# A change to a kernel

A Trainium2 kernel in raw Bass. Each change is traced through the code before it is run; then its result is given, and at the end why.

## The inputs

From the reference program:

~~~python
kernel_name = 'mk_flamingo_gated_d2_seqx_r8_71bb53'
~~~

The reference program's inputs, by name, type and shape:

~~~text
x: float32 [16, 64, 512]
ctx_1024: float32 [16, 64, 128]
_lenS2: int32 [16]
mask_SxS2_ff0: float32 [64, 64]
g_xattn: float32 [2]
g_ffn: float32 [2]
L0_xattn_L_sy: float32 [64, 64]
L0_xattn_L_gy_w: float32 [64, 128]
L0_xattn_L_gy_b: float32 [64]
L0_xattn_L_yy_w: float32 [512, 64]
L0_xattn_L_yy_b: float32 [512]
L0_xattn_L_ys: float32 [256, 512]
L0_xattn_L_ss: float32 [256, 64]
L0_xattn_L_gs_w: float32 [256, 128]
L0_xattn_L_gs_b: float32 [256]
L0_xattn_Wa_s: float32 [64, 64]
L0_xattn_Wa_h: float32 [64, 128]
L0_xattn_ba: float32 [64]
L0_xattn_conv_w: float32 [10, 1, 101]
L0_xattn_Wa_f: float32 [64, 10]
L0_xattn_va: float32 [64]
L0_ffn_gate_w: float32 [16, 512]
L0_ffn_bias: float32 [16]
L0_ffn_Wg: float32 [16, 256, 512]
L0_ffn_Wu: float32 [16, 256, 512]
L0_ffn_Wd: float32 [16, 512, 256]
L0_ffn_Sg: float32 [256, 512]
L0_ffn_Su: float32 [256, 512]
L0_ffn_Sd: float32 [512, 256]
L1_ffn_gate_w: float32 [16, 512]
L1_ffn_w_gate_up: float32 [16, 256, 512]
L1_ffn_w_down: float32 [16, 512, 128]
L1_ffn_shared_w_gate_up: float32 [1024, 512]
L1_ffn_shared_w_down: float32 [512, 512]
~~~

## The kernel

This version passes the check below. Parts that the changes do not touch are left out, as marked.

~~~python
from contextlib import ExitStack
import numpy as np
import concourse.bass as bass
from concourse import mybir
ALU = mybir.AluOpType
ACT = mybir.ActivationFunctionType
AX = mybir.AxisListType
F32 = mybir.dt.float32
F16 = mybir.dt.float16
BF16 = mybir.dt.bfloat16
I32 = mybir.dt.int32
U32 = mybir.dt.uint32
P = 128
B, L, H = 16, 64, 512
T, D, HS = 64, 128, 64
A, FCH, KW = 64, 10, 101
NTOK = B * L
NT = NTOK // P
HC = H // P
PAD = 13
KWP = KW + 2 * PAD
NU = T // 2
E = 16
G, R, HD = 8, 4, 16
EPS = 1e-5
PSCALE = 1024.0
class Moe:
    def __init__(self, tag, inter, top, shared):
        self.tag, self.I, self.K, self.shared = tag, inter, top, shared
        self.IC = inter // P
        self.NB = NTOK * top // P + E - 1
        assert self.NB % 4 == 3
class Turn:
    def __init__(self, j, c):
        self.j, self.c = j, c
        self.par, self.slot = c % 2, c % 4
        self.n = 4 * j + c
        self.h = 2 * j + c // 2
        self.q = j + c // 4
    def next(self, d=1):
        return Turn(self.j, self.c + d)
MOES = [Moe("f0", 256, 4, 1), Moe("f1", 128, 2, 2)]
NEG = -1e30
def constants():
    p = np.arange(P)
    cols = {
        "ident": np.eye(P),
        "dmask": (p[:, None] // B == np.arange(8)[None, :]),
        "bsel": (p[:, None] % B == np.arange(B)[None, :]),
        "bdmask": (p[:, None] // T == np.arange(B)[None, :] // 8),
        "tcount": np.broadcast_to(np.arange(T)[None, :], (P, T)),
        "half": np.full((P, 2 * NT), -0.5),
        "ones": np.ones((P, P)),
        "before": (p[:, None] < p[None, :]),
        "iota": np.broadcast_to(p[None, :], (P, P)),
        "prow": p[:, None],
        "tri": np.broadcast_to((np.arange(E)[None, :] < np.arange(E)[:, None]).reshape(1, E * E), (P, E * E)),
        "gmask": 0.25 * (p[:, None] // HD == np.arange(G)[None, :]),
        "vmask": (p[:, None] // T == (np.arange(P)[None, :] // HD) % 2),
    }
    where, parts, at = {}, [], 0
    for name, c in cols.items():
        c = np.asarray(c, np.float32)
        where[name] = (at, c.shape[1])
        parts.append(c)
        at += c.shape[1]
    return np.ascontiguousarray(np.concatenate(parts, 1)), where
def build(nc, a, out, stage):
    _, where = constants()
    with ExitStack() as ctx:
        def sb(name, shape, dt=F32):
            return ctx.enter_context(nc.sbuf_tensor(name, shape, dt))
        def ps(name, shape=(P, 512)):
            return ctx.enter_context(nc.psum_tensor(name, list(shape), F32))
        def sem(name):
            return ctx.enter_context(nc.semaphore(name))
        bank = [ps(f"bank{i}") for i in range(8)]
        const = sb("const", [P, sum(n for _, n in where.values())])
        def cn(name, rows=P):
            at, n = where[name]
            return const[0:rows, at:at + n]
        ident = cn("ident")
        xres = sb("xres", [P, NT, H])
        hid = sb("hid", [P, NT, H])
# ... lines 85 to 103 left out
        wafT = sb("wafT", [FCH, A])
        va2 = sb("va2", [P, 2])
        lgyT = sb("lgyT", [D, HS])
        lsyT = sb("lsyT", [HS, HS])
# ... lines 108 to 110 left out
        region = sb("region", [P, 3 * 4096])
        tr_f = region[:, 4096:8192]
        toep_w = region[:, 0:4096]
        toepA = toep_w[:, 0:2048].bitcast(BF16)
        toepB = toep_w[:, 2048:4096].bitcast(BF16)
        ctx3 = sb("ctx3", [P, 3, 8 * D], BF16)
        ctxr = sb("ctxr", [P, 8 * D])
        comb_d = nc.dram_tensor("comb_d", [P + T, A], F32).ap()
        enc = sb("enc", [P, NU * B])
        pre = region[0:HS, 8192:12288].rearrange("p (l g b) -> p l g b", l=L, g=4)
        ghist = sb("ghist", [D, L, B])
        shist = sb("shist", [HS, L + 1, B])
        prebuf = sb("prebuf", [HS, 4, B])
        s2 = sb("s2", [HS, B])
        c2 = sb("c2", [HS, B])
        al2 = sb("al2", [P, 2, B], F16)
        alr = sb("alr", [P, B])
        alr2 = sb("alr2", [P, B])
        encloc = sb("encloc", [P, NU * B])
        pact = sb("pact", [P, NU * B])
        th = sb("th", [P, NU * B])
        xexp = sb("xexp", [P, 4, 8, 2])
        nmax = sb("nmax", [B, 1])
        psum_e = sb("psum_e", [B, 1])
        prob = sb("prob", [B, T])
        rinv = sb("rinv", [B, 1])
        pn = sb("pn", [P, 2 * T])
        ae = sb("ae", [P, 2, B], F16)
        gT = sb("gT", [D, B])
        tg = sb("tg", [HS, 4, B])
        la = sb("la", [HS, B])
        lb = sb("lb", [HS, B])
        tc = sb("tc", [HS, B])
        yg = sb("yg", [HS + 1, NTOK])
        gw = sb("gw", [P, 2, HC, E])
        bias0 = sb("bias0", [P, E])
        wbuf1 = [region[:, i * 3072:i * 3072 + 2048].rearrange("p (c n) -> p c n", c=HC) for i in range(4)]
        wbuf2 = [region[:, i * 3072 + 2048:(i + 1) * 3072].rearrange("p (c n) -> p c n", c=2) for i in range(4)]
        xg = [sb(f"xg{i}", [P, H]) for i in range(2)]
        xgT = [sb(f"xgT{i}", [P, HC, P]) for i in range(2)]
# ... lines 151 to 155 left out
        NYG = 8
        yrow = [hidT[:, i // 2, (i % 2) * H:(i % 2 + 1) * H] for i in range(NYG)]
        NBM = MOES[0].NB
        KM = MOES[0].K
# ... lines 160 to 192 left out
        tli = sb("tli", [P, NBM], I32)
        halfg = sb("halfg", [P, 4])
        hd = [nc.dram_tensor(f"hid_d{m}", [NTOK, H], F32).ap() for m in range(2)]
        yd = [nc.dram_tensor(f"y_d{m}", [mo.NB * P, H], F32).ap() for m, mo in enumerate(MOES)]
        amask = sb("amask", [P, T])
        ctxD = sb("ctxD", [P, B, D])
        qb = [sb(f"qb{i}", [P, R * L]) for i in range(2)]
        kb = [sb(f"kb{i}", [P, G, T]) for i in range(2)]
        vb = [sb(f"vb{i}", [P, P]) for i in range(2)]
        sm = [sb(f"sm{i}", [P, G, T]) for i in range(2)]
        amax = [sb(f"amax{i}", [P, G]) for i in range(2)]
        ap_ = [encloc, pact]
        aT = [x[:, :].rearrange("p (c t) -> p c t", c=4) for x in (enc, th)]
        arec = [sb(f"arec{i}", [P, P]) for i in range(2)]
        attT = region[:, 8192:12288].rearrange("p (r t) -> p r t", r=R)
        LOC2 = [bank[0], bank[7]]
        LOC, SW, E8, EB, AT, GT, RG = bank[0], bank[1], bank[2], bank[3], bank[4], bank[5], bank[6]
        names = """x_in w_in dchain achain  rstd_rdy hid_rdy tr_rdy tr_used pre_mm pre_used toep_mm comb_rdy comb_st toep_in toep_hi toep_rest ctx_hi ctx_rest
        enc_mm enc_used w_ready init_rdy loc_rdy sw_rdy pact_rdy th_rdy e8_rdy x_rdy eb_rdy nmax_rdy p_rdy r_rdy at_rdy ae_rdy
        alT_rdy gt_rdy gT_rdy rg_rdy tg_rdy c2_rdy tc_rdy s_rdy prebuf_rdy ghist_rdy shist_rdy pb_free
        yg_mm yg_rdy y_mm x1_rdy out_done stat_rdy
        qkv_rdy as_mm  smx_rdy am_rdy aexp_rdy at_mm aT_rdy ao_mm ao_used attb_mm att_x""".split()
        for mo in MOES:
            names += [f"{mo.tag}_{n}" for n in """hid_st logit_mm  act_done exp_in route_oh pos_mm  hot_rdy hot_mm
            list_rdy eb_rdy w_in0 w_in1 w_in2 w_in3 xg_in0 xg_in1 xt_mm xt_rdy h_mm th_rdy  z_rdy zt_mm zt_rdy o_mm ob_rdy ob_st0 ob_st1
            sw_in sh_mm sh_th sh_z sh_zt sh_ztr sh_o sh_x yg_in0 yg_in1 yg_in2 yg_in3 yg_in4 yg_in5 yg_in6 yg_in7 yg_used""".split()]
        s = {n: sem(n) for n in names}
        block = ctx.enter_context(nc.Block())
        WLOADS = [(const[:, :], a["const"]), (ctxT[:, :, :], a["ctxT"]), (ctxP[:, :, :], a["ctxP"]), (lens_i[:, :], a["lens"]),
                  (lys[:, :, :], a["lysT"]), (lss[:, :], a["lssT"]), (lgs[:, :], a["lgsT"]), (gsb[:, :], a["gsb"]),
                  (wasT[:, 0, :], a["wasT"]), (wasT[:, 1, :], a["wasT"]), (wahT[:, :], a["wahT"]), (bacol[0:A, :], a["ba"]),
                  (bacol[A:P, :], a["ba"]), (wafT[:, :], a["wafT"]),
                  (lgyT[:, :], a["lgyT"]), (lsyT[:, :], a["lsyT"]), (gyb[:, :], a["gyb"]), (yyT[:, :], a["yyT"]),
                  (gates_g[:, :], a["gg"]), (gw[:, :, :, :], a["gw"]), (bias0[:, :], a["bias0"]),
                  (amask[0:T, :], a["amask"]), (amask[T:P, :], a["amask"]),
                  (ctxD[0:T, :, :], a["ctxD"]), (ctxD[T:P, :, :], a["ctxD"])]
        NW = len(WLOADS) + 3
        @block.sync
        def _(sp):
            for i in range(NT):
                sp.dma_start(xres[:, i, :], a["x"][i * P:(i + 1) * P, :]).then_inc(s["x_in"], 16)
            for dst, src in WLOADS:
                sp.dma_start(dst, src).then_inc(s["w_in"], 16)
            sp.wait_ge(s["init_rdy"], 1)
            sp.dma_start(convp[:, PAD:PAD + KW], a["convw"]).then_inc(s["w_in"], 16)
            sp.dma_start(va2[0:A, 1:2], a["va"]).then_inc(s["w_in"], 16)
            sp.dma_start(va2[A:P, 0:1], a["va"]).then_inc(s["w_in"], 16)
            sp.wait_ge(s["comb_rdy"], 1)
            sp.dma_start(comb_d[0:KWP, :], comb[0:KWP, :]).then_inc(s["comb_st"], 16)
            sp.wait_ge(s["comb_st"], 16)
            windows = bass.AP(comb_d.tensor, 0, [[A, T], [1, T * A]])
            for half in range(2):
                sp.dma_start(tr_f[half * T:(half + 1) * T, :], windows).then_inc(s["toep_in"], 16)
            def mixture(m):
                mo = MOES[m]
                q = lambda n: s[f"{mo.tag}_{n}"]
                for h in range(mo.shared):
                    if m == 0:
                        sp.wait_ge(s["loc_rdy"], 2 * L + 1)
                    else:
                        sp.wait_ge(s["f0_o_mm"], 4 + MOES[0].NB)
                    sp.dma_start(wbuf1[h][:, :, :], a[f"s1_{m}"][h]).then_inc(q("sw_in"), 16)
                    sp.dma_start(wbuf2[h][:, :, :], a[f"s2_{m}"][h]).then_inc(q("sw_in"), 16)
                for i in range(NT):
                    sp.wait_ge(s["hid_rdy"], (2 * m + 1) * NT + i + 1)
                    sp.dma_start(hd[m][i * P:(i + 1) * P, :], hid[:, i, :]).then_inc(q("hid_st"), 16)
                sp.wait_ge(q("eb_rdy"), 1)
                sp.wait_ge(q("sh_o"), NT * mo.shared)
                def weights(b):
                    sp.wait_ge(q("o_mm"), b.n + 1)
                    e = sp.value_load(ebi[0:1, bass.ds(b.n, 1)], min_val=0, max_val=E - 1)
                    sp.dma_start(wbuf1[b.slot][:, :, 0:2 * mo.I], a[f"w1_{m}"][bass.ds(e, 1)].rearrange("x p c n -> (x p) c n")).then_inc(q(f"w_in{b.slot}"), 16)
                    sp.dma_start(wbuf2[b.slot][:, 0:mo.IC, :], a[f"w2_{m}"][bass.ds(e, 1)].rearrange("x p c n -> (x p) c n")).then_inc(q(f"w_in{b.slot}"), 16)
                def store(b):
                    sp.wait_ge(q("ob_rdy"), b.n + 2)
                    sp.dma_start(yd[m][bass.ds(b.n * P, P), :], ob[b.par][:, :]).then_inc(q(f"ob_st{b.par}"), 16)
                def step(b, more=True):
                    if more:
                        weights(b.next(3))
                    store(b)
                for c_ in range(3):
                    weights(Turn(0, c_))
                step(Turn(0, 0))
                with sp.Fori(0, (mo.NB - 7) // 4) as j:
                    for c_ in range(1, 5):
                        step(Turn(j, c_))
# ... lines 279 to 282 left out
            for i in range(NT):
                sp.wait_ge(s["f1_yg_used"], MOES[1].K * (i + 1))
                sp.dma_start(out[i * P:(i + 1) * P, :], xres[:, i, :]).then_inc(s["out_done"], 16)
            sp.wait_ge(s["out_done"], 16 * NT)
        @block.vector
        def _(v):
            ch = [0]
            def link(ins):
                ch[0] += 1
                ins.then_inc(s["dchain"], 1)
                v.wait_ge(s["dchain"], ch[0])
            v.memset(convp[:, :], 0.0)
            link(v.memset(va2[:, :], 0.0))
            v.memset(s2[:, :], 0.0)
            v.memset(c2[:, :], 0.0)
            v.memset(al2[:, :, :], 0.0)
            v.memset(pn[:, :], 0.0)
            link(v.memset(yg[HS:HS + 1, :], 1.0))
            v.memset(prebuf[:, 0, 0:1], 0.0).then_inc(s["init_rdy"], 1)
            v.memset(alr[:, :], 0.0).then_inc(s["alT_rdy"], 1)
            v.memset(alr2[:, :], 0.0).then_inc(s["s_rdy"], 1)
            def layernorm_stats():
                for i in range(NT):
                    ins = v.bn_stats(stats[:, i, :], xres[:, i, :])
                link(ins)
                for i in range(NT):
                    ins = v.bn_aggr(mv[:, i, :], stats[:, i, :])
                link(ins)
                v.tensor_scalar(vareps[:, :], mv[:, :, 1], EPS, None, ALU.add).then_inc(s["stat_rdy"], 1)
            def layernorm_apply(n):
                v.wait_ge(s["rstd_rdy"], n)
                if n >= 3:
                    v.wait_ge(s["f0_hid_st"], 16 * NT)
                for i in range(NT):
                    src, dst = xres[:, i, :], hid[:, i, :]
                    if n == 3:
                        src = src.rearrange("p (g r d) -> p g r d", g=G, r=R)
                        dst = dst.rearrange("p (r g d) -> p g r d", g=G, r=R)
                    v.tensor_scalar(dst, src, mv[:, i, 0:1], rstd[:, i:i + 1], ALU.subtract,
                                    ALU.mult).then_inc(s["hid_rdy"], 1)
            def transposed(n):
                for i in range(NT):
                    v.wait_ge(s["tr_rdy"], (n - 1) * NT + i + 1)
                    src = bank[i % 2][:, :].rearrange("p (c t) -> p c t", c=HC)
                    if n == 3:
                        dst = hidT[:, :, :].rearrange("p c t -> p (c t)").rearrange(
                            "p (b c l) -> p c l b", b=B, c=HC)[:, :, i * 8:(i + 1) * 8, :]
                        for c in range(HC):
                            ins = v.tensor_copy(dst[:, c], src[:, c].rearrange("p (l b) -> p l b", b=B))
                        ins.then_inc(s["tr_used"], 1)
                    else:
                        v.tensor_copy(hidT[:, :, i * P:(i + 1) * P], src).then_inc(s["tr_used"], 1)
# ... lines 335 to 345 left out
            link(v.memset(nmax[:, :], 0.0))
            v.tensor_scalar(maskb[:, :], cn("tcount", B), lens_f[:, 0:1], NEG, ALU.is_ge, ALU.mult).then_inc(s["w_ready"], 1)
            for n in range(8):
                g, hf = n // 2, n % 2
                v.wait_ge(s["pre_mm"], n + 1)
                v.tensor_scalar(pre[:, hf * 32:(hf + 1) * 32, g, :],
                                bank[n % 2][0:HS, :].rearrange("p (l b) -> p l b", b=B), gsb[:, g:g + 1],
                                2.0 if g == 2 else 1.0, ALU.add, ALU.mult).then_inc(s["pre_used"], 1)
            v.wait_ge(s["enc_mm"], 1)
            v.tensor_scalar(enc[:, :], bank[2][:, :], bacol[:, 0:1], None, ALU.add).then_inc(s["enc_used"], 1)
            v.wait_ge(s["toep_mm"], 1)
            v.tensor_scalar(comb[0:KWP, :], bank[3][0:KWP, 0:A], 1.0 / PSCALE, None, ALU.mult).then_inc(s["comb_rdy"], 1)
            cflat = ctxP[:, :, :].rearrange("p j d -> p (j d)")
            v.tensor_scalar(cflat, cflat, 1.0 / PSCALE, None, ALU.mult).then_inc(s["ctx_rest"], 1)
            v.wait_ge(s["ctx_hi"], 1)
            v.tensor_tensor(ctxr[:, :], cflat, ctx3[:, 0, :], ALU.subtract).then_inc(s["ctx_rest"], 1)
            v.wait_ge(s["ctx_hi"], 2)
            v.tensor_tensor(ctx3[:, 2, :], ctxr[:, :], ctx3[:, 1, :], ALU.subtract).then_inc(s["ctx_rest"], 1)
            v.wait_ge(s["toep_hi"], 1)
            v.tensor_tensor(tr_f[T:P, :], tr_f[T:P, :], toepA[T:P, :], ALU.subtract).then_inc(s["toep_rest"], 1)
            v.wait_ge(s["toep_hi"], 2)
            v.tensor_tensor(toepB[T:P, :], tr_f[T:P, :], toepA[T:P, :], ALU.subtract).then_inc(s["toep_rest"], 1)
            base = ch[0]
            PER = 6
            with v.Fori(0, L) as l:
                k = [0]
                def clink(ins):
                    k[0] += 1
                    ins.then_inc(s["dchain"], 1)
                    v.wait_ge(s["dchain"], base + l * PER + k[0])
                for half in range(2):
                    v.wait_ge(s["loc_rdy"], 2 * l + half + 1)
                    sl = slice(half * 256, (half + 1) * 256)
                    clink(v.tensor_tensor(encloc[:, sl], enc[:, sl], LOC2[half][:, 0:256], ALU.add))
                    if half == 0:
                        v.wait_ge(s["sw_rdy"], l + 1)
                    for c in (2 * half, 2 * half + 1):
                        sl = slice(c * P, (c + 1) * P)
                        v.tensor_tensor(pact[:, sl].rearrange("p (u b) -> p u b", b=B),
                                        encloc[:, sl].rearrange("p (u b) -> p u b", b=B),
                                        SW[:, 0:B].unsqueeze(1).broadcast_to([P, 8, B]), ALU.add).then_inc(s["pact_rdy"], 1)
                v.wait_ge(s["e8_rdy"], l + 1)
                v.tensor_tensor(xexp[:, :, :, :],
                                E8[:, 0:8].rearrange("p (c t) -> p c t", c=4).unsqueeze(2).broadcast_to([P, 4, 8, 2]),
                                cn("dmask").unsqueeze(1).unsqueeze(3).broadcast_to([P, 4, 8, 2]),
                                ALU.mult).then_inc(s["x_rdy"], 1)
                v.wait_ge(s["eb_rdy"], l + 1)
                v.tensor_reduce(nmax[:, :], EB[0:B, 0:T], AX.X, ALU.max, negate=True).then_inc(s["nmax_rdy"], 1)
                v.wait_ge(s["p_rdy"], l + 1)
                clink(v.reciprocal(rinv[:, :], psum_e[:, :]))
                v.tensor_scalar(pn[0:B, :].rearrange("p (r t) -> p r t", r=2), prob[:, :].unsqueeze(1).broadcast_to([B, 2, T]),
                                rinv[:, 0:1], PSCALE, ALU.mult, ALU.mult).then_inc(s["r_rdy"], 1)
                v.wait_ge(s["at_rdy"], l + 1)
                clink(v.tensor_copy(al2[:, 0, :], AT[:, 0:B]))
                clink(v.tensor_tensor(al2[:, 1, :], AT[:, 0:B], al2[:, 0, :], ALU.subtract))
                v.tensor_tensor(ae[:, :, :], al2[:, :, :], cn("bdmask").unsqueeze(1).broadcast_to([P, 2, B]),
                                ALU.mult).then_inc(s["ae_rdy"], 1)
                v.wait_ge(s["gt_rdy"], l + 1)
                v.wait_ge(s["ghist_rdy"], l + 1)
                v.tensor_reduce(gT[:, :], GT[:, 0:2 * B].rearrange("p (s b) -> p b s", s=2), AX.X,
                                ALU.add).then_inc(s["gT_rdy"], 1)
                v.wait_ge(s["tg_rdy"], l + 1)
                v.scalar_tensor_tensor(la[:, :], tg[:, 0, :], 1.0, tg[:, 2, :], ALU.add, ALU.mult)
                clink(v.scalar_tensor_tensor(lb[:, :], tg[:, 1, :], 1.0, c2[:, :], ALU.add, ALU.mult))
                v.scalar_tensor_tensor(c2[:, :], lb[:, :], 0.5, la[:, :], ALU.mult, ALU.add).then_inc(s["c2_rdy"], 1)
                v.wait_ge(s["tc_rdy"], l + 1)
                v.wait_ge(s["shist_rdy"], l + 1)
                v.scalar_tensor_tensor(s2[:, :], tg[:, 3, :], 1.0, tc[:, :], ALU.add, ALU.mult).then_inc(s["s_rdy"], 1)
                assert k[0] == PER
            ch[0] += L * PER
            for i in range(NT):
                v.wait_ge(s["y_mm"], i + 1)
# ... lines 418 to 422 left out
            def route(m):
                mo = MOES[m]
                K, NB, NK = mo.K, mo.NB, NT * mo.K
                q = lambda n: s[f"{mo.tag}_{n}"]
                g_ffn = gates_g[:, 2 + m:3 + m]
                if m == 0:
                    v.wait_ge(q("act_done"), 1)
                    link(v.tensor_scalar(sc2[:, :, :], sc[:, :, :], 0.5, 0.5, ALU.mult, ALU.add))
                    link(v.tensor_tensor(sc[:, :, :], sc2[:, :, :], bias0[:, :].unsqueeze(1).broadcast_to([P, NT, E]),
                                         ALU.add))
                else:
                    v.wait_ge(q("logit_mm"), 1)
                    lg = bank[6][:, 0:NT * E].rearrange("p (i e) -> p i e", e=E)
                    link(v.tensor_reduce(smax[:, :], lg, AX.X, ALU.max))
                    v.tensor_tensor(sc2[:, :, :], lg, smax[:, :].unsqueeze(2).broadcast_to([P, NT, E]),
                                    ALU.subtract).then_inc(q("exp_in"), 1)
                    v.wait_ge(q("act_done"), 1)
                    link(v.tensor_reduce(wsum[:, :], sc[:, :, :], AX.X, ALU.add))
                    link(v.reciprocal(winv[:, :], wsum[:, :]))
                    link(v.tensor_tensor(sc[:, :, :], sc[:, :, :], winv[:, :].unsqueeze(2).broadcast_to([P, NT, E]), ALU.mult))
                for i in range(NT):
                    ins = v.max(top8[:, i, :], sc[:, i, :])
# ... lines 445 to 449 left out
                oh = onehot[:, 0:NK, :]
                link(v.tensor_tensor(oh, cn("iota")[:, 0:E].unsqueeze(1).broadcast_to([P, NK, E]),
                                     idxf[:, 0:NK].unsqueeze(2).broadcast_to([P, NK, E]), ALU.is_equal))
                v.tensor_reduce(msum[:, :, :], oh.rearrange("p (i k) e -> p i e k", k=K), AX.X,
                                ALU.add).then_inc(q("route_oh"), 1)
# ... lines 455 to 458 left out
                link(v.tensor_scalar(winv[:, :], winv[:, :], g_ffn, None, ALU.mult))
                link(v.tensor_tensor(wk[:, :, 0:K], top8[:, :, 0:K], winv[:, :].unsqueeze(2).broadcast_to([P, NT, K]), ALU.mult))
                pos = bank[7][:, 0:NT * E].rearrange("p (i e) -> p i e", e=E)
                tot = bank[7][:, NT * E:2 * NT * E].rearrange("p (i e) -> p i e", e=E)
# ... lines 463 to 469 left out
                link(v.tensor_copy(nblk[:, :], nblk_j[:, :]))
                link(v.tensor_tensor(trib[:, :, :], nblk[:, :].unsqueeze(1).broadcast_to([P, E, E]),
                                     cn("tri").rearrange("p (a b) -> p a b", a=E), ALU.mult))
                link(v.tensor_reduce(bstart[:, :], trib[:, :, :], AX.X, ALU.add))
                link(v.tensor_tensor(bend[:, :], bstart[:, :], nblk[:, :], ALU.add))
                link(v.tensor_tensor(ecmp[:, 0:NB, :], bend[:, :].unsqueeze(1).broadcast_to([P, NB, E]),
                                     cn("iota")[:, 0:NB].unsqueeze(2).broadcast_to([P, NB, E]), ALU.is_le))
                link(v.tensor_reduce(ebf[:, 0:NB], ecmp[:, 0:NB, :], AX.X, ALU.add))
                v.tensor_scalar(ebi[:, 0:NB], ebf[:, 0:NB], float(E - 1), None, ALU.min).then_inc(q("eb_rdy"), 1)
                link(v.scalar_tensor_tensor(place[:, :, :], bstart[:, :].unsqueeze(1).broadcast_to([P, NT, E]), float(P),
                                            cum[:, :, :], ALU.mult, ALU.add))
                link(v.tensor_tensor(place[:, :, :], place[:, :, :], pos, ALU.add))
# ... lines 482 to 491 left out
                for n in range(NK):
                    if n >= 4:
                        v.wait_ge(q("hot_mm"), n - 3)
                    v.tensor_scalar(lowhot[n % 4][:, :], cn("iota"), slow[:, n:n + 1], None, ALU.is_equal)
                    v.tensor_scalar(highhot[n % 4][:, 0, 0:NB], cn("iota")[:, 0:NB], shigh[:, n:n + 1], cn("prow"),
                                    ALU.is_equal, ALU.mult)
                    v.tensor_scalar(highhot[n % 4][:, 1, 0:NB], cn("iota")[:, 0:NB], shigh[:, n:n + 1], float(n // K),
                                    ALU.is_equal, ALU.mult).then_inc(q("hot_rdy"), 1)
                v.wait_ge(q("hot_mm"), NK)
# ... lines 501 to 503 left out
            def shared(m):
                mo = MOES[m]
                q = lambda n: s[f"{mo.tag}_{n}"]
                N = NT * mo.shared
                def inner(n):
                    p_ = n % 2
                    hb = bank[p_]
                    v.wait_ge(q("sh_th"), n + 1)
                    link(v.scalar_tensor_tensor(ga[p_][:, :], gth[p_][:, :], 1.0, hb[:, 0:256], ALU.add, ALU.mult))
                    v.tensor_tensor(zb[p_][:, :], ga[p_][:, :], hb[:, 256:512], ALU.mult).then_inc(q("sh_z"), 1)
                def outer(n):
                    p_ = n % 2
                    v.wait_ge(q("sh_zt"), n + 1)
                    v.tensor_copy(zT[p_][:, :, :], bank[2][:, 0:256].rearrange("p (c t) -> p c t", c=2)).then_inc(q("sh_ztr"), 1)
                    v.wait_ge(q("sh_o"), n + 1)
                    i = n % NT
                    if n >= NT:
                        v.wait_ge(q("sh_x"), n - NT + 1)
                    v.scalar_tensor_tensor(xres[:, i, :], bank[3 + p_][:, :], halfg[:, 2 + m:3 + m], xres[:, i, :],
                                           ALU.mult, ALU.add).then_inc(q("sh_x"), 1)
# ... lines 524 to 528 left out
            def experts(m):
                mo = MOES[m]
                I, IC = mo.I, mo.IC
                q = lambda n: s[f"{mo.tag}_{n}"]
                base = ch[0]
                def inner(b):
                    v.wait_ge(q("th_rdy"), b.n + 1)
                    v.scalar_tensor_tensor(ga[b.par][:, 0:I], gth[b.par][:, 0:I], 1.0, bank[2 + b.par][:, 0:I], ALU.add,
                                           ALU.mult).then_inc(s["dchain"], 1)
                    v.wait_ge(s["dchain"], base + 1 + b.n)
                    v.tensor_tensor(zb[b.par][:, 0:I], ga[b.par][:, 0:I], bank[2 + b.par][:, I:2 * I], ALU.mult).then_inc(q("z_rdy"), 1)
                def outer(b):
                    v.wait_ge(q("zt_mm"), b.n + 1)
                    v.tensor_copy(zT[b.par][:, 0:IC, :], bank[4][:, 0:I].rearrange("p (c t) -> p c t", c=IC)).then_inc(q("zt_rdy"), 1)
                def step(b, first=False):
                    if not first:
                        outer(b.next(-1))
                    inner(b)
# ... lines 547 to 567 left out
            def attention():
                base = ch[0]
                def scores(n, par):
                    v.wait_ge(s["as_mm"], n + 1)
                    v.wait_ge(s["aexp_rdy"], n + 1)
                    sb_ = bank[par][:, :].rearrange("p (g t) -> p g t", g=G)
                    v.tensor_tensor(sm[par][:, :, :], sb_, amask[:, :].unsqueeze(1).broadcast_to([P, G, T]),
                                    ALU.add).then_inc(s["smx_rdy"], 1)
                    v.wait_ge(s["smx_rdy"], n + 1)
                    v.tensor_reduce(amax[par][:, :], sm[par][:, :, :], AX.X, ALU.max).then_inc(s["dchain"], 1)
                    v.wait_ge(s["dchain"], base + 1 + n)
                    v.tensor_tensor(sm[par][:, :, :], sm[par][:, :, :], amax[par][:, :].unsqueeze(2).broadcast_to([P, G, T]),
                                    ALU.subtract).then_inc(s["am_rdy"], 1)
                def norm(n, par, b, rp):
                    v.wait_ge(s["ao_mm"], n + 5)
                    v.reciprocal(arec[par][:, :], bank[4 + par][:, P:2 * P]).then_inc(s["ao_used"], 1)
                    v.wait_ge(s["ao_used"], 2 * n + 5)
                    dst = attT[:, :, :].rearrange("p r (l b) -> p b r l", b=B)[:, bass.ds(b, 1), 2 * rp:2 * rp + 2, :]
                    v.tensor_tensor(dst, bank[4 + par][:, 0:P].rearrange("p (x r l) -> p x r l", x=1, r=2),
                                    arec[par][:, :].rearrange("p (x r l) -> p x r l", x=1, r=2), ALU.mult).then_inc(s["ao_used"], 1)
                def step(n, q_, b, first=False, last=False):
                    if not last:
                        scores(n, q_ % 2)
                    if not first:
                        norm(n - 2, q_ % 2, b - 1, q_ % 2)
                N = 2 * B
# ... lines 594 to 629 left out
        def _(g):
            def rstds(n):
                g.wait_ge(s["stat_rdy"], n)
                g.tensor_tensor(rstd[:, :], vareps[:, :], cn("half")[:, 0:NT], ALU.pow).then_inc(s["rstd_rdy"], 1)
            g.wait_ge(s["w_in"], 16 * NW)
            rstds(1)
            g.wait_ge(s["pre_used"], 8)
            g.wait_ge(s["init_rdy"], 1)
            g.memset(shist[:, 0, :], 0.0).then_inc(s["shist_rdy"], 1)
            g.memset(ghist[:, 0, :], 0.0).then_inc(s["ghist_rdy"], 1)
# ... lines 640 to 665 left out
                def batch(b, par):
                    g.wait_ge(s["ao_mm"], 2 * b + 2)
                    g.tensor_copy(qb[par][:, :], qT[:, bass.ds(b, 1), :].rearrange("p x y -> p (x y)"))
                    g.tensor_tensor(kb[par][:, :, :], ctxT[:, :, bass.ds(b, 1)].rearrange("p t x -> p x t").broadcast_to([P, G, T]),
                                    cn("gmask").unsqueeze(2).broadcast_to([P, G, T]), ALU.mult)
                    g.tensor_tensor(vb[par][:, :], ctxD[:, bass.ds(b, 1), :].rearrange("p x y -> p (x y)"), cn("vmask"),
                                    ALU.mult).then_inc(s["qkv_rdy"], 1)
# ... lines 673 to 682 left out
        def _(c):
# ... lines 684 to 690 left out
            c.wait_ge(s["toep_in"], 32)
            c.copy(toepA[:, :], tr_f[:, :]).then_inc(s["toep_hi"], 1)
            c.wait_ge(s["toep_rest"], 1)
            c.copy(toepA[T:P, :], tr_f[T:P, :]).then_inc(s["toep_hi"], 1)
            with c.Fori(0, L) as l:
                for n in range(4):
                    c.wait_ge(s["pact_rdy"], 4 * l + n + 1)
                    c.activation(th[:, n * P:(n + 1) * P], pact[:, n * P:(n + 1) * P], ACT.Tanh).then_inc(s["th_rdy"], 1)
                c.wait_ge(s["nmax_rdy"], l + 1)
                c.activation(prob[:, :], EB[0:B, 0:T], ACT.Exp, bias=nmax[:, 0:1],
                             accum_out=psum_e[:, :]).then_inc(s["p_rdy"], 1)
                c.wait_ge(s["rg_rdy"], l + 1)
                c.activation(tg[:, :, :], RG[0:HS, 0:4 * B].rearrange("p (g b) -> p g b", g=4), ACT.Tanh,
# ... lines 704 to 706 left out
            for n in range(2):
                c.wait_ge(s["yg_mm"], n + 1)
                c.activation(yg[0:HS, n * 512:(n + 1) * 512], bank[2 + n][0:HS, :], ACT.Tanh,
                             bias=gyb[:, 0:1]).then_inc(s["yg_rdy"], 1)
            def mixture(m):
                mo = MOES[m]
                I = mo.I
# ... lines 714 to 726 left out
                def turned(b):
                    c.wait_ge(q("xt_mm"), b.n + 3)
                    c.copy(xgT[b.par][:, :, :], bank[b.par][:, :].rearrange("p (c t) -> p c t", c=HC)).then_inc(q("xt_rdy"), 1)
                def inner(b):
                    c.wait_ge(q("h_mm"), b.n + 1)
                    c.activation(gth[b.par][:, 0:I], bank[2 + b.par][:, 0:I], ACT.Tanh, scale=0.5).then_inc(q("th_rdy"), 1)
                def out_(b):
                    c.wait_ge(q("o_mm"), b.n + 5)
                    c.wait_ge(q(f"ob_st{b.par}"), 16 * (b.h + 1))
                    c.mul(ob[b.par][:, :], bank[5][:, :], 0.5).then_inc(q("ob_rdy"), 1)
                def step(b, first=False, last=False):
                    if not last:
                        turned(b.next())
                    if not first:
                        out_(b.next(-1))
                    inner(b)
# ... lines 743 to 745 left out
                turned(Turn(0, 0))
                step(Turn(0, 0), first=True)
                with c.Fori(0, (mo.NB - 3) // 4) as j:
                    for c_ in range(1, 5):
                        step(Turn(j, c_))
                step(Turn(0, mo.NB - 2))
                step(Turn(0, mo.NB - 1), last=True)
                out_(Turn(0, mo.NB - 1))
            def attention():
                def probs(n, par):
                    c.wait_ge(s["am_rdy"], n + 1)
                    c.activation(ap_[par][:, :], sm[par][:, :, :].rearrange("p g t -> p (g t)"), ACT.Exp).then_inc(s["aexp_rdy"], 1)
                def turned(n, par):
                    c.wait_ge(s["at_mm"], n + 1)
                    c.copy(aT[par][:, :, :], bank[2 + par][:, :].rearrange("p (c t) -> p c t", c=4)).then_inc(s["aT_rdy"], 1)
                def step(n, q_, first=False, last=False):
                    if not last:
                        probs(n, q_ % 2)
                    if not first:
                        turned(n - 1, (q_ + 1) % 2)
                N = 2 * B
                c.sem_inc(s["aexp_rdy"], 2)
                for n in range(2):
                    step(n, n, first=n == 0)
                with c.Fori(0, (N - 4) // 4) as j:
                    for q_ in range(4):
# ... lines 772 to 778 left out
        def _(t):
            def turn_hidden(n):
                for i in range(NT):
                    t.wait_ge(s["hid_rdy"], (n - 1) * NT + i + 1)
                    if i >= 2:
                        t.wait_ge(s["tr_used"], (n - 1) * NT + i - 1)
                    for c in range(HC):
                        ins = t.transpose(bank[i % 2][:, c * P:(c + 1) * P], hid[:, i, c * P:(c + 1) * P], ident)
                    ins.then_inc(s["tr_rdy"], 1)
            t.wait_ge(s["w_in"], 16 * NW)
            turn_hidden(1)
            t.wait_ge(s["w_ready"], 1)
            t.wait_ge(s["tr_used"], NT)
            for n in range(8):
                gi, hf = n // 2, n % 2
                if n >= 2:
                    t.wait_ge(s["pre_used"], n - 1)
                for c in range(HC):
                    ins = t.matmul(bank[n % 2][0:HS, :], lys[:, c, gi * HS:(gi + 1) * HS],
                                   hidT[:, c, hf * 512:(hf + 1) * 512], start=(c == 0), stop=(c == HC - 1))
                ins.then_inc(s["pre_mm"], 1)
            for t2 in range(2):
                ins = t.matmul(bank[2][t2 * A:(t2 + 1) * A, :], wahT[:, :], ctxT[:, 1 - t2:T:2, :], start=True, stop=True)
            ins.then_inc(s["enc_mm"], 1)
            t.matmul(bank[3][0:KWP, 0:A], convp[:, :], wafT[:, :], start=True, stop=True).then_inc(s["toep_mm"], 1)
            t.wait_ge(s["pre_used"], 8)
            t.wait_ge(s["enc_used"], 1)
            t.wait_ge(s["comb_rdy"], 1)
            t.wait_ge(s["ctx_rest"], 3)
            t.wait_ge(s["toep_rest"], 2)
            t.transpose(bank[7][0:B, 0:B], ident[0:B, 0:B], ident[0:B, 0:B]).then_inc(s["pb_free"], 1)
            def locations(us):
                for u in us:
                    w = slice((NU - 1 - u) * P, (NU - u) * P)
                    dst = LOC2[u // 16][:, (u % 16) * B:(u % 16 + 1) * B]
                    t.matmul(dst, toepA[:, w], al2[:, 0, :], start=True, stop=False)
                    t.matmul(dst, toepA[:, w], al2[:, 1, :], start=False, stop=False)
                    ins = t.matmul(dst, toepB[T:P, w], al2[T:P, 0, :], start=False, stop=True)
                return ins
            t.wait_ge(s["alT_rdy"], 1)
            locations(range(0, 16)).then_inc(s["loc_rdy"], 1)
            with t.Fori(0, L) as l:
                locations(range(16, NU)).then_inc(s["loc_rdy"], 1)
                t.wait_ge(s["prebuf_rdy"], l + 1)
                t.wait_ge(s["s_rdy"], l + 1)
                t.matmul(SW[:, 0:B], wasT[:, :, :].rearrange("p r a -> p (r a)"), s2[:, :], start=True,
                         stop=True).then_inc(s["sw_rdy"], 1)
                t.matmul(EB[0:B, 0:T], ident[0:B, 0:B], maskb[:, :], start=True, stop=False)
                for n in range(4):
                    t.wait_ge(s["th_rdy"], 4 * l + n + 1)
                    ins = t.matmul(E8[:, 2 * n:2 * n + 2], th[:, n * P:(n + 1) * P], va2[:, :], start=True, stop=True)
                ins.then_inc(s["e8_rdy"], 1)
                t.wait_ge(s["x_rdy"], l + 1)
                t.matmul(EB[0:B, 0:T], cn("bsel"), xexp[:, :, :, :].rearrange("p c u t -> p (c u t)"), start=False,
                         stop=True).then_inc(s["eb_rdy"], 1)
                t.matmul(RG[0:HS, 0:4 * B], ident[0:HS, 0:HS], prebuf[:, :, :].rearrange("p g b -> p (g b)"), start=True, stop=False)
                for g in range(4):
                    ins = t.matmul(RG[0:HS, g * B:(g + 1) * B], lss[:, g * HS:(g + 1) * HS], s2[:, :], start=False, stop=False)
                ins.then_inc(s["pb_free"], 1)
                t.wait_ge(s["r_rdy"], l + 1)
                t.transpose(AT[:, 0:P], pn[:, :], ident).then_inc(s["at_rdy"], 1)
                t.wait_ge(s["ae_rdy"], l + 1)
                for j in range(8):
                    for k in range(3):
                        ins = t.matmul(GT[:, 0:2 * B].rearrange("p (s b) -> p s b", s=2)[:, :, j:B:8],
                                       ctx3[:, k, j * D:(j + 1) * D], ae[:, :, j:B:8], start=(k == 0), stop=(k == 2))
                ins.then_inc(s["gt_rdy"], 1)
                locations(range(0, 6))
                t.wait_ge(s["gT_rdy"], l + 1)
                for g in range(4):
                    ins = t.matmul(RG[0:HS, g * B:(g + 1) * B], lgs[:, g * HS:(g + 1) * HS], gT[:, :], start=False,
                                   stop=(g == 3))
                ins.then_inc(s["rg_rdy"], 1)
                locations(range(6, 16)).then_inc(s["loc_rdy"], 1)
            t.wait_ge(s["ghist_rdy"], L + 1)
            t.wait_ge(s["shist_rdy"], L)
            for n in range(2):
                t.matmul(bank[2 + n][0:HS, :], lgyT[:, :], ghist[:, n * 32:(n + 1) * 32, :], start=True, stop=False)
                t.matmul(bank[2 + n][0:HS, :], lsyT[:, :], shist[:, n * 32:(n + 1) * 32, :], start=False,
                         stop=True).then_inc(s["yg_mm"], 1)
            for i in range(NT):
                t.wait_ge(s["yg_rdy"], i // 4 + 1)
                if i >= 2:
                    t.wait_ge(s["x1_rdy"], i - 1)
                t.matmul(bank[i % 2][:, :], yg[:, i * P:(i + 1) * P], yyT[:, :], start=True, stop=True).then_inc(s["y_mm"], 1)
            def mixture(m):
                mo = MOES[m]
                I, IC, K, NB = mo.I, mo.IC, mo.K, mo.NB
                q = lambda n: s[f"{mo.tag}_{n}"]
                t.wait_ge(s["tr_used"], (2 * m + 2) * NT)
                for i in range(NT):
                    for c in range(HC):
# ... lines 871 to 873 left out
                def sh_in(n):
                    h, i, p_ = n // NT, n % NT, n % 2
                    t.wait_ge(q("sw_in"), 32 * mo.shared)
                    if n >= 2:
                        t.wait_ge(q("sh_z"), n - 1)
                    for c in range(HC):
                        ins = t.matmul(bank[p_][:, :], hidT[:, c, i * P:(i + 1) * P], wbuf1[h][:, c, :], start=(c == 0),
                                       stop=(c == HC - 1))
                    ins.then_inc(q("sh_mm"), 1)
                def sh_turn(n):
                    t.wait_ge(q("sh_z"), n + 1)
                    if n >= 1:
                        t.wait_ge(q("sh_ztr"), n)
                    for c in range(2):
                        ins = t.transpose(bank[2][:, c * P:(c + 1) * P], zb[n % 2][:, c * P:(c + 1) * P], ident)
                    ins.then_inc(q("sh_zt"), 1)
                def sh_out(n):
                    t.wait_ge(q("sh_ztr"), n + 1)
                    if n >= 2:
                        t.wait_ge(q("sh_x"), n - 1)
                    for c in range(2):
                        ins = t.matmul(bank[3 + n % 2][:, :], zT[n % 2][:, c, :], wbuf2[n // NT][:, c, :], start=(c == 0),
                                       stop=(c == 1))
                    ins.then_inc(q("sh_o"), 1)
                t.wait_ge(q("route_oh"), 1)
                rhs = msum[:, :, :].rearrange("p i e -> p (i e)")
                t.matmul(bank[7][:, 0:NT * E], cn("before"), rhs, start=True, stop=True)
                t.matmul(bank[7][:, NT * E:2 * NT * E], cn("ones"), rhs, start=True, stop=True).then_inc(q("pos_mm"), 1)
                for n in range(NT * K):
                    t.wait_ge(q("hot_rdy"), n + 1)
                    t.matmul(bank[6][:, 0:2 * NB], lowhot[n % 4][:, :], highhot[n % 4][:, :, 0:NB], start=(n == 0),
                             stop=(n == NT * K - 1)).then_inc(q("hot_mm"), 1)
                N = NT * mo.shared
# ... lines 907 to 913 left out
                def turn(b):
                    t.wait_ge(q(f"xg_in{b.par}"), 16 * (b.h + 1))
                    for c in range(HC):
                        ins = t.transpose(bank[b.par][:, c * P:(c + 1) * P], xg[b.par][:, c * P:(c + 1) * P], ident)
                    ins.then_inc(q("xt_mm"), 1)
                def inner(b):
                    t.wait_ge(q(f"w_in{b.slot}"), 32 * (b.q + 1))
                    t.wait_ge(q("xt_rdy"), b.n + 1)
                    for c in range(HC):
                        ins = t.matmul(bank[2 + b.par][:, 0:2 * I], xgT[b.par][:, c, :], wbuf1[b.slot][:, c, 0:2 * I], start=(c == 0),
                                       stop=(c == HC - 1))
                    ins.then_inc(q("h_mm"), 1)
                def zturn(b):
                    t.wait_ge(q("z_rdy"), b.n + 1)
                    for c in range(IC):
                        ins = t.transpose(bank[4][:, c * P:(c + 1) * P], zb[b.par][:, c * P:(c + 1) * P], ident)
                    ins.then_inc(q("zt_mm"), 1)
                def outer(b):
                    t.wait_ge(q("zt_rdy"), b.n + 1)
                    t.wait_ge(q("ob_rdy"), b.n + 1)
                    for c in range(IC):
                        ins = t.matmul(bank[5][:, :], zT[b.par][:, c, :], wbuf2[b.slot][:, c, :], start=(c == 0), stop=(c == IC - 1))
                    ins.then_inc(q("o_mm"), 1)
                def step(b, first=False, last=False):
                    if not last:
                        turn(b.next())
                    if not first:
                        zturn(b.next(-1))
                    inner(b)
                    if not first:
                        outer(b.next(-1))
                t.sem_inc(q("xt_mm"), 2)
                t.sem_inc(q("o_mm"), 4)
                turn(Turn(0, 0))
                step(Turn(0, 0), first=True)
                with t.Fori(0, (NB - 3) // 4) as j:
                    for c_ in range(1, 5):
                        step(Turn(j, c_))
                step(Turn(0, NB - 2))
                step(Turn(0, NB - 1), last=True)
                zturn(Turn(0, NB - 1))
                outer(Turn(0, NB - 1))
            def attention():
                def scores(n, par, bpar, b, rp):
                    t.wait_ge(s["qkv_rdy"], b + 1)
                    t.matmul(bank[par][:, :], qb[bpar][:, rp * P:(rp + 1) * P], kb[bpar][:, :, :], start=True,
                             stop=True).then_inc(s["as_mm"], 1)
                def turn(n, par):
                    t.wait_ge(s["aexp_rdy"], n + 3)
                    for c in range(4):
                        ins = t.transpose(bank[2 + par][:, c * P:(c + 1) * P], ap_[par][:, c * P:(c + 1) * P], ident)
                    ins.then_inc(s["at_mm"], 1)
                def values(n, par, bpar):
                    t.wait_ge(s["aT_rdy"], n + 1)
                    t.wait_ge(s["ao_used"], 2 * n + 2)
                    for c in range(4):
                        t.matmul(bank[4 + par][32 * c:32 * c + 32, 0:P], vb[bpar][:, 32 * c:32 * c + 32], aT[par][:, c, :],
                                 start=True, stop=True)
                    for c in range(4):
                        ins = t.matmul(bank[4 + par][32 * c:32 * c + 32, P:2 * P], cn("vmask")[:, 0:32], aT[par][:, c, :],
                                       start=True, stop=True)
                    ins.then_inc(s["ao_mm"], 1)
                def step(n, q_, b, bq, scr=True, trn=True, val=True):
                    if scr:
                        scores(n, q_ % 2, bq % 2, b, q_ % 2)
                    if trn:
                        turn(n - 1, (q_ + 1) % 2)
                    if val:
                        values(n - 2, q_ % 2, (bq + 1) % 2)
                N = 2 * B
# ... lines 984 to 1005 left out
def up_layout(w):
    n, rows, _ = w.shape
    return w.reshape(n, rows, HC, P).transpose(0, 3, 2, 1)
def down_layout(w):
    n, _, inner = w.shape
    return w.reshape(n, H, inner // P, P).transpose(0, 3, 2, 1)
def kernel(**inp):
# ... lines 1013 to 1052 left out
    aps = {k: nc.dram_tensor("in_" + k, list(x.shape), mybir.dt.from_np(x.dtype), kind="ExternalInput").ap()
           for k, x in arrays.items()}
    out = nc.dram_tensor("out_0", [NTOK, H], F32, kind="ExternalOutput").ap()
# ... lines 1056 to 1059 left out
~~~

## The check

Each version is built for the chip and then run in the instruction-level simulator with its race detector on. The run must end, and the outputs must be finite and agree with the reference within bounds. A version can fail by a data race, a semaphore race, a deadlock, NaN or inf, wrong values, a read of memory that it has not written, or a refusal by the build. The simulator fills memory that was never written with NaN and refuses most reads of bytes that still belong to an earlier tile.

## Change 1, to the kernel above

~~~diff
--- before.py
+++ after.py
@@ -129,7 +129,6 @@
         encloc = sb("encloc", [P, NU * B])
         pact = sb("pact", [P, NU * B])
         th = sb("th", [P, NU * B])
-        xexp = sb("xexp", [P, 4, 8, 2])
         nmax = sb("nmax", [B, 1])
         psum_e = sb("psum_e", [B, 1])
         prob = sb("prob", [B, T])
@@ -208,7 +207,7 @@
         LOC2 = [bank[0], bank[7]]
         LOC, SW, E8, EB, AT, GT, RG = bank[0], bank[1], bank[2], bank[3], bank[4], bank[5], bank[6]
         names = """x_in w_in dchain achain  rstd_rdy hid_rdy tr_rdy tr_used pre_mm pre_used toep_mm comb_rdy comb_st toep_in toep_hi toep_rest ctx_hi ctx_rest
-        enc_mm enc_used w_ready init_rdy loc_rdy sw_rdy pact_rdy th_rdy e8_rdy x_rdy eb_rdy nmax_rdy p_rdy r_rdy at_rdy ae_rdy
+        enc_mm enc_used w_ready init_rdy loc_rdy sw_rdy pact_rdy th_rdy al_rdy eb_rdy nmax_rdy p_rdy r_rdy at_rdy ae_rdy
         alT_rdy gt_rdy gT_rdy rg_rdy tg_rdy c2_rdy tc_rdy s_rdy prebuf_rdy ghist_rdy shist_rdy pb_free
         yg_mm yg_rdy y_mm x1_rdy out_done stat_rdy
         qkv_rdy as_mm  smx_rdy am_rdy aexp_rdy at_mm aT_rdy ao_mm ao_used attb_mm att_x""".split()
@@ -248,7 +247,7 @@
                 q = lambda n: s[f"{mo.tag}_{n}"]
                 for h in range(mo.shared):
                     if m == 0:
-                        sp.wait_ge(s["loc_rdy"], 2 * L + 1)
+                        sp.wait_ge(s["yg_mm"], 1)
                     else:
                         sp.wait_ge(s["f0_o_mm"], 4 + MOES[0].NB)
                     sp.dma_start(wbuf1[h][:, :, :], a[f"s1_{m}"][h]).then_inc(q("sw_in"), 16)
@@ -366,7 +365,7 @@
             v.wait_ge(s["toep_hi"], 2)
             v.tensor_tensor(toepB[T:P, :], tr_f[T:P, :], toepA[T:P, :], ALU.subtract).then_inc(s["toep_rest"], 1)
             base = ch[0]
-            PER = 6
+            PER = 5
             with v.Fori(0, L) as l:
                 k = [0]
                 def clink(ins):
@@ -384,11 +383,6 @@
                         v.tensor_tensor(pact[:, sl].rearrange("p (u b) -> p u b", b=B),
                                         encloc[:, sl].rearrange("p (u b) -> p u b", b=B),
                                         SW[:, 0:B].unsqueeze(1).broadcast_to([P, 8, B]), ALU.add).then_inc(s["pact_rdy"], 1)
-                v.wait_ge(s["e8_rdy"], l + 1)
-                v.tensor_tensor(xexp[:, :, :, :],
-                                E8[:, 0:8].rearrange("p (c t) -> p c t", c=4).unsqueeze(2).broadcast_to([P, 4, 8, 2]),
-                                cn("dmask").unsqueeze(1).unsqueeze(3).broadcast_to([P, 4, 8, 2]),
-                                ALU.mult).then_inc(s["x_rdy"], 1)
                 v.wait_ge(s["eb_rdy"], l + 1)
                 v.tensor_reduce(nmax[:, :], EB[0:B, 0:T], AX.X, ALU.max, negate=True).then_inc(s["nmax_rdy"], 1)
                 v.wait_ge(s["p_rdy"], l + 1)
@@ -396,7 +390,8 @@
                 v.tensor_scalar(pn[0:B, :].rearrange("p (r t) -> p r t", r=2), prob[:, :].unsqueeze(1).broadcast_to([B, 2, T]),
                                 rinv[:, 0:1], PSCALE, ALU.mult, ALU.mult).then_inc(s["r_rdy"], 1)
                 v.wait_ge(s["at_rdy"], l + 1)
-                clink(v.tensor_copy(al2[:, 0, :], AT[:, 0:B]))
+                v.tensor_copy(al2[:, 0, :], AT[:, 0:B]).then_inc(s["al_rdy"], 1)
+                v.wait_ge(s["al_rdy"], l + 1)
                 clink(v.tensor_tensor(al2[:, 1, :], AT[:, 0:B], al2[:, 0, :], ALU.subtract))
                 v.tensor_tensor(ae[:, :, :], al2[:, :, :], cn("bdmask").unsqueeze(1).broadcast_to([P, 2, B]),
                                 ALU.mult).then_inc(s["ae_rdy"], 1)
@@ -807,49 +802,56 @@
             t.wait_ge(s["ctx_rest"], 3)
             t.wait_ge(s["toep_rest"], 2)
             t.transpose(bank[7][0:B, 0:B], ident[0:B, 0:B], ident[0:B, 0:B]).then_inc(s["pb_free"], 1)
-            def locations(us):
+            def locations(us, parts=3, first=0):
                 for u in us:
                     w = slice((NU - 1 - u) * P, (NU - u) * P)
                     dst = LOC2[u // 16][:, (u % 16) * B:(u % 16 + 1) * B]
-                    t.matmul(dst, toepA[:, w], al2[:, 0, :], start=True, stop=False)
-                    t.matmul(dst, toepA[:, w], al2[:, 1, :], start=False, stop=False)
-                    ins = t.matmul(dst, toepB[T:P, w], al2[T:P, 0, :], start=False, stop=True)
+                    if first == 0:
+                        t.matmul(dst, toepA[:, w], al2[:, 0, :], start=(u % 16 == 0), stop=False)
+                        ins = t.matmul(dst, toepB[T:P, w], al2[T:P, 0, :], start=False, stop=False)
+                    if parts == 3:
+                        ins = t.matmul(dst, toepA[:, w], al2[:, 1, :], start=False, stop=(u % 16 == 15))
                 return ins
+            U0, U1, U2 = 9, 12, 27
             t.wait_ge(s["alT_rdy"], 1)
             locations(range(0, 16)).then_inc(s["loc_rdy"], 1)
+            locations(range(16, U2))
             with t.Fori(0, L) as l:
-                locations(range(16, NU)).then_inc(s["loc_rdy"], 1)
                 t.wait_ge(s["prebuf_rdy"], l + 1)
                 t.wait_ge(s["s_rdy"], l + 1)
                 t.matmul(SW[:, 0:B], wasT[:, :, :].rearrange("p r a -> p (r a)"), s2[:, :], start=True,
                          stop=True).then_inc(s["sw_rdy"], 1)
+                locations(range(U2, NU)).then_inc(s["loc_rdy"], 1)
                 t.matmul(EB[0:B, 0:T], ident[0:B, 0:B], maskb[:, :], start=True, stop=False)
                 for n in range(4):
                     t.wait_ge(s["th_rdy"], 4 * l + n + 1)
-                    ins = t.matmul(E8[:, 2 * n:2 * n + 2], th[:, n * P:(n + 1) * P], va2[:, :], start=True, stop=True)
-                ins.then_inc(s["e8_rdy"], 1)
-                t.wait_ge(s["x_rdy"], l + 1)
-                t.matmul(EB[0:B, 0:T], cn("bsel"), xexp[:, :, :, :].rearrange("p c u t -> p (c u t)"), start=False,
-                         stop=True).then_inc(s["eb_rdy"], 1)
+                    for u in range(8 * n, 8 * n + 8):
+                        ins = t.matmul(EB[0:B, 2 * u:2 * u + 2], th[:, u * B:(u + 1) * B], va2[:, :], start=False, stop=(u == NU - 1))
+                ins.then_inc(s["eb_rdy"], 1)
                 t.matmul(RG[0:HS, 0:4 * B], ident[0:HS, 0:HS], prebuf[:, :, :].rearrange("p g b -> p (g b)"), start=True, stop=False)
                 for g in range(4):
                     ins = t.matmul(RG[0:HS, g * B:(g + 1) * B], lss[:, g * HS:(g + 1) * HS], s2[:, :], start=False, stop=False)
                 ins.then_inc(s["pb_free"], 1)
                 t.wait_ge(s["r_rdy"], l + 1)
                 t.transpose(AT[:, 0:P], pn[:, :], ident).then_inc(s["at_rdy"], 1)
+                t.wait_ge(s["al_rdy"], l + 1)
+                locations(range(0, U0), parts=2)
                 t.wait_ge(s["ae_rdy"], l + 1)
                 for j in range(8):
                     for k in range(3):
                         ins = t.matmul(GT[:, 0:2 * B].rearrange("p (s b) -> p s b", s=2)[:, :, j:B:8],
                                        ctx3[:, k, j * D:(j + 1) * D], ae[:, :, j:B:8], start=(k == 0), stop=(k == 2))
                 ins.then_inc(s["gt_rdy"], 1)
-                locations(range(0, 6))
+                locations(range(0, U0), first=2)
+                locations(range(U0, U1))
                 t.wait_ge(s["gT_rdy"], l + 1)
                 for g in range(4):
                     ins = t.matmul(RG[0:HS, g * B:(g + 1) * B], lgs[:, g * HS:(g + 1) * HS], gT[:, :], start=False,
                                    stop=(g == 3))
                 ins.then_inc(s["rg_rdy"], 1)
-                locations(range(6, 16)).then_inc(s["loc_rdy"], 1)
+                locations(range(U1, 16)).then_inc(s["loc_rdy"], 1)
+                locations(range(16, U2))
+            locations(range(U2, NU))
             t.wait_ge(s["ghist_rdy"], L + 1)
             t.wait_ge(s["shist_rdy"], L)
             for n in range(2):
~~~

### Trace

1. Hunks in order.
 - `xexp` buffer removed.
 - Semaphores `e8_rdy` and `x_rdy` removed, `al_rdy` added.
 - The SP load of `wbuf1[0]`/`wbuf2[0]` for m=0 waits `yg_mm` 1 instead of `loc_rdy` 2L+1.
 - `PER` 6 to 5.
 - The DVE `xexp` multiply and its wait removed.
 - `al2[:, 0, :]` copy signals `al_rdy` instead of `dchain`.
 - PE: `locations` gains `parts` and `first`, with one start per bank (u=0, u=16); the ranges are re-cut at U0=9, U1=12, U2=27; the energies go straight into EB by 32 small matmuls; bank 7's work is split over the loop edge, with a tail after the loop.

2. Chain count. The `clink` calls now are encloc half 0, encloc half 1, rinv, `al2[:, 1, :]` and lb, which is 5. The assert holds, and `base + l * PER + k[0]` with l=63 ends at base+320, equal to `ch[0] += L * PER`.

3. `al_rdy`. DVE increments once a trip and waits l+1 on itself, so `al2[:, 0, :]` has landed before the subtraction reads it. The Trainium skill (VectorE page) warns that the drain does not protect a same-engine read after write; this wait does. `ae` reads both halves: half 0 is covered by `al_rdy`, half 1 by the following `clink`. PE also waits l+1; only one increment per trip exists, so no other can meet the wait.

4. Is the direct energy product the same mapping? Before, E8 row (u%8)*16+b, column 2c+t was expanded by `dmask` and folded by `bsel` into EB[b, c*16+(u%8)*2+t]. Now `th[:, u*B:(u+1)*B]` is a [128,16] stationary operand and `va2` a [128,2] moving one, giving [16,2] at columns 2u:2u+2. For u=0 these are columns 0,1; u=13 (c=1, u%8=5) old 16+10=26, new 26; u=31 columns 62,63. The two agree. The outputs sit at PSUM partitions 0-15, fp32, one bank, which is legal.

5. EB accumulation. `maskb` with start=True writes all 64 columns in bank 3, clearing and then setting their bits; each small matmul with start=False adds once to its two columns. `eb_rdy` is on u=31, and the TensorE page states that matmuls complete in program order, so all 32 have landed. For n=0 the wait is `th_rdy` 4l+1 and u=0..7 use th columns 0:128, exactly ACT's first piece; n=3 uses 384:512.

6. What did the removed waits `e8_rdy` and `x_rdy` guard? They guarded E8 and `xexp`, both gone from the loop. Could EB be rewritten while read? In trip l+1 PE has passed `r_rdy` l+1, which follows `p_rdy` (ACT's Exp) and the `nmax` reduction. Could `th` be overwritten early? ACT's next tanh needs next-trip `pact_rdy`, which follows DVE's `eb_rdy` wait. `pact` is covered by the same route: tanh done, `th_rdy`, PE, `eb_rdy`, DVE.

7. Written bits in `locations`, bank 0. At u=0 the first matmul starts; by the PSUM page it clears the whole 2 KiB bank over the written quadrants, here all four. u=1..8 with start=False meet clear bits: the first matmul overwrites, the toepB one adds. The `first=2` pass adds `toepA` times `al2[:, 1, :]` for u=0..8. Then u=9..11 and 12..15 run with all three parts, first write overwriting, stop at 15. No other start touches bank 0 between; the matmuls in between go to GT (bank 5) and RG (bank 6). This is the page's idiom of one `first_mm` per bank with disjoint columns, so nothing from trip l-1 survives and the NaN fill of bank 7 is never added.

8. Bank 7: u=16 starts at the end of trip l-1 (or in the prologue), u=17..26 follow, and u=27..31 come after SW in trip l. Between them only SW (bank 1) is written. Both parts use the same `al2`: DVE rewrites it only after `at_rdy` l+1, on a PE transpose issued after u=31 of that trip. So the split operand is consistent.

9. Does PE rewrite bank 0 while DVE reads it? `locations(range(0, U0), parts=2)` follows the wait on `al_rdy` l+1, and DVE's bank 0 read of trip l was clinked earlier. DVE's next bank 0 read waits `loc_rdy` 2l+3, incremented on u=15. At that time PE writes bank 7, another bank. Does PE rewrite bank 7 under DVE? u=16 at the trip's end follows `th_rdy` 4l+4, hence both `encloc` halves. DVE's bank 7 read waits 2l+2, on u=31. While DVE forms `al2[:, 1, :]` from AT (bank 4), PE writes bank 0. Bank conflicts are excluded.

10. The partial pass reads `al2[:, 0, :]` only, while DVE writes `al2[:, 1, :]`: different bytes. The `first=2` pass comes after `ae_rdy` l+1, which DVE signals after the clinked write of half 1.

11. Counts of `loc_rdy`: prologue 1; trip 0 gives 2 and 3; trip 30 gives 62 and 63; trip 63 gives 128 and 129. DVE's last wait is 2*63+2=128. Deadlock question: PE in trip l now waits `prebuf_rdy` and `s_rdy` l+1 before signalling 2l+2. `s_rdy` l+1 is DVE's end of trip l-1 (l=0: the alr2 memset), needing no 2l+2. The lines producing `prebuf_rdy` are left out; its `pb_free` increments keep their counts and their places relative to `s_rdy`. In DVE, half 0 needs `sw_rdy`, which precedes the moved work.

12. Does the tail's `locations(range(U2, NU))` still read `toepA` when SP loads over region[:, 0:3072]? `yg_mm` 1 rides on a later matmul in PE order, so the tail is complete. `yg_mm` needs ghist and shist, not this load, so no cycle. yg writes bank 2 (last read under `enc_used`) and bank 3 (read before `r_rdy` 64); y writes banks 0 and 1, whose readers finished.

13. Row tiles: the K=64 toepB matmul still sits between K=128 matmuls sharing its rows, into the same bank; the order of the terms changes only fp32 rounding.

14. Weighing: no fault followed from any printed line. The riskiest new access is u=1..15 writing without start; `start=(u % 16 == 0)` clears the bank once beforehand. The other is the early read of `al2[:, 0, :]`, closed by `t.wait_ge(s["al_rdy"], l + 1)`. The forecast is that the run ends with values within bounds.

Verdict before the run: it passes the check (chance of passing: 88 in 100).

### Result

The version passed the check.

## Why change 1 passed

A near version failed with a data race:

~~~text
RaceCondition: Single-core race (core 0)
WRITE(region) without proper synchronization with prior op READ(region) which is PE instruction #10615, but this WRITE is only synchronized with PE instructions through #10612. The current op is SDMA packets on HWDGE queue of SP (qSPDynamicHW) engines 0,1,2,3,4,5,6,7,8,9,10,11,12,13,14,15 (#39 on engine 0).
Prior Instruction I-3454 :  PE Matmult out=[dt.float32@bank7_set:[[512, 128], [1, 16]]] in=[dt.float16@al2_set+16:[[32, 128], [1, 16]], dt.bfloat16@region_set+1920:[[24576, 128], [1, 128]]] start_tensor_calc=False stop_tensor_calc=False tile_size=(128, 128) tile_position=(0, 0) 
[cut]
~~~

From that version to this one:

~~~diff
--- before.py
+++ after.py
@@ -248,5 +248,5 @@
                 for h in range(mo.shared):
                     if m == 0:
-                        sp.wait_ge(s["loc_rdy"], 2 * L + 1)
+                        sp.wait_ge(s["yg_mm"], 1)
                     else:
                         sp.wait_ge(s["f0_o_mm"], 4 + MOES[0].NB)
@@ -852,4 +852,5 @@
                 locations(range(U1, 16)).then_inc(s["loc_rdy"], 1)
                 locations(range(16, U2))
+            locations(range(U2, NU))
             t.wait_ge(s["ghist_rdy"], L + 1)
             t.wait_ge(s["shist_rdy"], L)
~~~

The weakest place is the end of the loop. Before the change, `locations(range(6, 16))` held the last Toeplitz reads of a trip, so `loc_rdy` 2L+1 = 129 marked the last Toeplitz read of `region`. The change puts `locations(range(16, U2))` after that increment, and SP's loads into `wbuf1[0]` and `wbuf2[0]` overwrite the same buffer.

The near version kept `sp.wait_ge(s["loc_rdy"], 2 * L + 1)`. Its message shows this. The PE read is `region_set+1920` into bank 7 with `al2_set+16`. For u=16 the window starts at (31-16)*128 = 1920, and the operand is `al2[:, 1, :]`. PE #10615 is the third matmul of u=16, and SP's write was synchronized only through #10612, which fits u=15's last matmul. BF16 elements 1920 to 2047 are words 960 to 1023 of `region`, inside `wbuf1[0]`'s 0:2048, so that load is likely the write.

The passing version waits `sp.wait_ge(s["yg_mm"], 1)`. That increment rides on a matmul issued after the loop and every Toeplitz read. The rule that decides it is the TensorE page's: matmuls complete in program order, so a semaphore on a later matmul covers earlier ones.

The trace in hindsight. The forecast was right. Step 12 decided it: it asks whether late `toepA` reads meet SP's load and closes that with `yg_mm` 1 in PE order, the point the near run confirms. It did not spell out that `loc_rdy` 129 would no longer suffice, though step 11 counted it. Step 11 rested in part on left-out lines, the producers of `prebuf_rdy`; the pass settles in the simulator that no deadlock arises there. The pass also settles steps 4 and 7, the EB columns and the single start per bank, in values. Step 13's row-tile remark rests on no printed rule that closes it, and the simulator's pass settles nothing about the chip.

To carry over. When matmuls that read a buffer move behind the semaphore increment that used to mark its last use, check that each wait guarding the buffer's reuse now covers those reads, for example through an increment on a later matmul.
